# A change to a kernel

A Trainium2 kernel in raw Bass for eight cores. Each change is traced through the code before it is run; then its result is given, and at the end why.

## The inputs

From the reference program:

~~~python
kernel_name = 'mk_sandwich_d1_jaxref_2048_504ff4'
def setup_inputs(seed: int = 0):
    np.random.seed(seed)
    _w = jnp.asarray
    def _L0_attn_setup():
        import jax, jax.numpy as jnp
        import numpy as np
        NUM_HEADS = 16
        def _l2_normalize_complex(z):
            n = jnp.sqrt(jnp.sum(jnp.abs(z) ** 2, axis=-1, keepdims=True))
            return z / n
        key = jax.random.key(seed)
        k1, k2, k3, k4 = jax.random.split(key, 4)
        B, S, D = (4, 4096, 2048)
        scale = 1.0 / np.sqrt(D)
        return {'x': jax.random.normal(k1, (B, S, D), dtype=jnp.float32), 'W_q': jax.random.normal(k2, (D, D), dtype=jnp.float32) * scale, 'W_kv': jax.random.normal(k3, (D, D), dtype=jnp.float32) * scale, 'W_o': jax.random.normal(k4, (D, D), dtype=jnp.float32) * scale}
    _L0_attn_in = _L0_attn_setup()
    def _L0_ffn_setup():
        import jax, jax.numpy as jnp
        import numpy as np
        K = 2
        SCALING = 16.0 / 16.0
        key = jax.random.key(seed)
        ks = jax.random.split(key, 7)
        B, T, D, O, E, R = (2, 4096, 2048, 2048, 8, 16)
        return {'x': jax.random.normal(ks[0], (B, T, D), dtype=jnp.float32), 'W': jax.random.normal(ks[1], (O, D), dtype=jnp.float32) * (1.0 / np.sqrt(D)), 'b': jax.random.normal(ks[2], (O,), dtype=jnp.float32) * 0.02, 'lora_A': jax.random.normal(ks[3], (E, R, D), dtype=jnp.float32) * (1.0 / np.sqrt(D)), 'lora_B': jax.random.normal(ks[4], (E, O, R), dtype=jnp.float32) * 0.02, 'gate_w': jax.random.normal(ks[5], (E, D), dtype=jnp.float32) * 0.02, 'gate_b': jax.random.normal(ks[6], (E,), dtype=jnp.float32) * 0.02}
    _L0_ffn_in = _L0_ffn_setup()
    _d = {
        "L0_attn_x": _L0_attn_in["x"],
        "L0_attn_W_q": _L0_attn_in["W_q"],
        "L0_attn_W_kv": _L0_attn_in["W_kv"],
        "L0_attn_W_o": _L0_attn_in["W_o"],
        "L0_ffn_W": _L0_ffn_in["W"],
        "L0_ffn_b": _L0_ffn_in["b"],
        "L0_ffn_lora_A": _L0_ffn_in["lora_A"],
        "L0_ffn_lora_B": _L0_ffn_in["lora_B"],
        "L0_ffn_gate_w": _L0_ffn_in["gate_w"],
        "L0_ffn_gate_b": _L0_ffn_in["gate_b"],
    }
    _x0 = _d["L0_attn_x"]
    _d["L0_attn_x"] = jax.random.normal(jax.random.fold_in(jax.random.key(seed), 1), (8, 2048, 2048), dtype=_x0.dtype)
    del _x0
    return _d
~~~

## The kernel

This version passes the check below. Parts that the changes do not touch are left out, as marked.

~~~python
import numpy as np
import ml_dtypes
import concourse.bass as bass
import concourse.mybir as mybir
from concourse.bass_utils import run_bass_kernel_spmd
F32 = mybir.dt.float32
BF16 = mybir.dt.bfloat16
AF = mybir.ActivationFunctionType
ALU = mybir.AluOpType
D = 2048
S = 2048
NT = 16
HD = 128
NCH = 16
NSET = 16
EPS = 1e-5
NCORES = 8
BF = ml_dtypes.bfloat16
def _host_consts():
    j = np.arange(HD)
    f = np.arange(64)
    ang = 2.0 * np.pi * (np.outer(f, j) % HD) / HD
# ... lines 23 to 41 left out
def slot_of(s, b):
    return 2 * b + s if s < 2 else 8 + 4 * (s - 2) + b
SLOTS = [(i % 2, i // 2) for i in range(8)] + [(s, b) for s in range(2, NSET) for b in range(4)]
LAST = len(SLOTS) - 1
NPART = [8, 8, 8, 4]
# ... lines 47 to 52 left out
def fold_o_at(h):
    return 24 + 16 * (h // 2) + 8 + 4 * (h % 2)
FIRST_FOLDS = [4, 5, 6, 7, 0, 1, 2, 3, 4, 5, 6, 7, 4, 5, 6, 7]
NFOLD = 192
def fold_bank(n):
    return FIRST_FOLDS[n] if n < 16 else 4 + n % 3
def fold_before(n):
    for m in range(n - 1, -1, -1):
        if fold_bank(m) == fold_bank(n):
            return m
    return None
def by_dve(n):
    return n < 24 and n % 2 == 1
def copied_act(n):
    return n // 2 + 1 if n < 24 else n - 11
def copied_dve(n):
    return (n + 1) // 2
def raw_slot_w(s, a):
    return 2 * s + a if s < 2 else a
def raw_count_w(s):
    return 1 if s < 2 else s
def ybank(t, nn):
    return 2 * ((2 * t + nn // 2) % 3) + nn % 2
def fbank(t, nn):
    return 2 * ((2 * (NT + t) + nn // 2) % 3) + nn % 2
def build_nc():
    nc = bass.Bass("TRN2", target_bir_lowering=False,
                   dynamic_dma_scratch_size=16384)
    xt_d = nc.dram_tensor("xt", [4, 128, 8192], F32, kind="ExternalInput")
    x_d = nc.dram_tensor("x", [S, D], F32, kind="ExternalInput")
    wq_d = nc.dram_tensor("wq", [D, D], F32, kind="ExternalInput")
    wkv_d = nc.dram_tensor("wkv", [D, D], F32, kind="ExternalInput")
    wot_d = nc.dram_tensor("wot", [D, D], F32, kind="ExternalInput")
    wt_d = nc.dram_tensor("wt", [D, D], F32, kind="ExternalInput")
    agw_d = nc.dram_tensor("agw", [128, NCH * 136], F32, kind="ExternalInput")
    bbt_d = nc.dram_tensor("bbt", [128, D], F32, kind="ExternalInput")
    bias_d = nc.dram_tensor("bias", [128, D], F32, kind="ExternalInput")
    gb_d = nc.dram_tensor("gb", [128, 8], F32, kind="ExternalInput")
    phit_d = nc.dram_tensor("phit", [HD, HD], BF16, kind="ExternalInput")
    psi_d = nc.dram_tensor("psi", [HD, HD], BF16, kind="ExternalInput")
    bones_d = nc.dram_tensor("bones", [HD, HD], BF16, kind="ExternalInput")
    ident_d = nc.dram_tensor("ident", [HD, HD], BF16, kind="ExternalInput")
    sgn_d = nc.dram_tensor("sgn", [HD, 1], F32, kind="ExternalInput")
    x1s_d = nc.dram_tensor("x1s", [S, D], BF16, kind="Internal")
    wos_d = nc.dram_tensor("wos", [128, 4 * 8192], BF16, kind="Internal")
    out_d = nc.dram_tensor("out", [S, D], F32, kind="ExternalOutput")
    XT = nc.alloc_sbuf_tensor("XT", [128, 32768], BF16)
    VH = nc.alloc_sbuf_tensor("VH", [128, 32768], BF16)
    WK = nc.alloc_sbuf_tensor("WK", [128, 39936], BF16)
    XTF = XT.bitcast(F32)
    WKF = WK.bitcast(F32)
    PHIT = nc.alloc_sbuf_tensor("PHIT", [HD, HD], BF16)
    PSI = nc.alloc_sbuf_tensor("PSI", [HD, HD], BF16)
    BONES = nc.alloc_sbuf_tensor("BONES", [HD, HD], BF16)
    IDENT = nc.alloc_sbuf_tensor("IDENT", [HD, HD], BF16)
    SM = nc.alloc_sbuf_tensor("SM", [128, 144], F32)
    RAW = [WK[:, i * 2048:(i + 1) * 2048] for i in range(4)]
    WF = [WK[:, 8192 + i * 4096:8192 + (i + 1) * 4096] for i in range(3)]
    KT = WK[:, 20480:24576]
    QT = WK[:, 24576:28672]
    KT2 = VH[:, 10 * 2048:12 * 2048]
    KC = WK[:, 28672:32768]
    SQ2 = [WK[:, 32768 + i * 1536:32768 + i * 1536 + 1024] for i in range(2)]
    SQS = [WK[:, 33792 + i * 1536:33792 + i * 1536 + 512] for i in range(2)]
    LNT = [WKF[:, 17920 + i * 512:17920 + (i + 1) * 512] for i in range(2)]
    INV = [WK[:, 37888 + i * 512:37888 + (i + 1) * 512] for i in range(2)]
    T1A = VH[:, 14 * 2048:16 * 2048]
    T1B = WK[:, 0:4096]
    STG = [VH[:, 12 * 2048:13 * 2048], VH[:, 13 * 2048:14 * 2048]]
    AGW = WK[:, 28672:30848]
    BBT = WK[:, 30848:32896]
    X = [WK[:, 32896:34944], WK[:, 34944:36992]]
    XN = WK[:, 36992:39040]
    XAS = [WK[:, 39040 + i * 128:39040 + (i + 1) * 128] for i in range(2)]
    XAST = [WK[:, 39296 + i * 128:39296 + (i + 1) * 128] for i in range(2)]
    BIAS = XTF[:, 2048:4096]
    X1R = [XT[:, 8192 + i * 2048:8192 + (i + 1) * 2048] for i in range(3)]
    Y = [XTF[:, 7168 + i * 2048:7168 + (i + 1) * 2048] for i in range(3)]
    def wchunk(c, lo, hi):
        base = WK if c < 14 else XT
        off = c * 2048 if c < 14 else (c - 14) * 2048
        return base[:, off + lo:off + hi]
    SGN = SM[:, 0:1]
    EPSC = SM[:, 1:2]
    ZERO = SM[:, 2:3]
    SUM = [SM[:, 3 + i:4 + i] for i in range(2)]
    NMEAN = [SM[:, 5 + i:6 + i] for i in range(2)]
    ST = SM[:, 8:32]
    MV = SM[:, 32:34]
    LV = SM[:, 34:35]
    RS = SM[:, 35:36]
    NMR = SM[:, 36:37]
    ST3 = SM[:, 40:64]
    MV3 = SM[:, 64:66]
    LV3 = SM[:, 66:67]
    RS3 = SM[:, 67:68]
    GBB = SM[:, 72:80]
    LG = SM[:, 80:88]
    M8 = SM[:, 88:96]
    EX = SM[:, 96:104]
    W8 = SM[:, 104:112]
    NM1 = SM[:, 112:113]
    GS = SM[:, 113:114]
    GR = SM[:, 114:115]
    PS = nc.alloc_psum_tensor("PS", [128, 4096], F32)
    PSB = PS.bitcast(BF16)
    def bank(b, lo=0, hi=512):
        return PS[:, b * 512 + lo:b * 512 + hi]
    def spec(s):
# ... lines 162 to 164 left out
    def spec_block(s, b):
        return spec(s).rearrange("p (r t) -> p r t", r=2)[:, :, b * 512:(b + 1) * 512]
    def sem(name):
        return nc.alloc_semaphore(name)
# ... lines 169 to 176 left out
    d_agw, d_bbt, d_bias = sem("d_agw"), sem("d_bbt"), sem("d_bias")
    d_x1s = [sem("d_x1s%d" % i) for i in range(2)]
    d_x1r = [sem("d_x1r%d" % i) for i in range(3)]
    d_out = [sem("d_out%d" % i) for i in range(3)]
    d_fin = [sem("d_fin%d" % i) for i in range(4)]
    folded = sem("pe_folded")
    projected = sem("pe_projected")
    normed = sem("pe_normed")
    multiplied = sem("pe_multiplied")
    headed = sem("pe_headed")
    turned = sem("pe_turned")
    transposed = sem("pe_transposed")
    fed = sem("pe_fed")
    summed = sem("act_summed")
    copied_a = sem("act_copied")
    evacuated = sem("act_evacuated")
    logged = sem("act_logged")
# ... lines 194 to 196 left out
    rstd_f = sem("act_rstd_f")
    exped = sem("act_exped")
    xnt_copied = sem("act_xnt_copied")
    turned_out = sem("act_turned_out")
    shifted = sem("act_shifted")
    eps_set = sem("dve_eps_set")
    centered = sem("dve_centered")
    copied_d = sem("dve_copied")
    squared = sem("dve_squared")
# ... lines 206 to 210 left out
    x1_half = sem("dve_x1_half")
# ... lines 212 to 215 left out
    added = sem("dve_added")
    var_f = sem("dve_var_f")
    nmr_made = sem("dve_nmr_made")
    finished = sem("dve_finished")
    def gpsimd_program(e):
        def load_w(s, a):
            i = raw_slot_w(s, a)
            if s == 2:
                e.wait_ge(folded, fold_w_at(0, a) + 4)
            elif s > 2:
                e.wait_ge(folded, fold_w_at(s - 1, a) + 4)
            src = wkv_d if s % 2 == 0 else wq_d
            h = 2 * (s // 2) + a
            e.dma_start(RAW[i], src.ap()[h * 128:(h + 1) * 128, :]).then_inc(d_raw[i], 16)
        def load_o(h):
            i = 2 + h % 2
            e.wait_ge(folded, fold_w_at(1, h) + 4 if h < 2 else fold_o_at(h - 2) + 4)
            e.dma_start(RAW[i], wot_d.ap()[h * 128:(h + 1) * 128, :]).then_inc(d_raw[i], 16)
        def load_xt(b):
            w = 8192 // NPART[b]
            for k in range(NPART[b]):
                e.dma_start(XT[:, b * 8192 + k * w:b * 8192 + (k + 1) * w],
                            xt_d.ap()[b, :, k * w:(k + 1) * w]).then_inc(d_xt[b][k], 16)
        for s in range(2):
            for a in range(2):
                load_w(s, a)
        load_xt(0)
        load_xt(1)
        load_w(2, 0)
        load_w(2, 1)
        load_xt(2)
        load_xt(3)
        load_w(3, 0)
        load_w(3, 1)
        load_o(0)
        load_o(1)
        for s, b in SLOTS[8:]:
            if b < 2 and s + 2 < NSET:
                load_w(s + 2, b)
            if b >= 2 and s <= 8:
                load_o(2 * (s - 2) + b)
        e.wait_ge(vh_made, 16)
        e.wait_ge(projected, LAST + 1)
        e.wait_ge(normed, LAST + 1)
        e.wait_ge(inverted, LAST + 1)
        for t in range(2):
            e.dma_start(X[t], x_d.ap()[t * 128:(t + 1) * 128, :]).then_inc(d_x[t], 16)
        for t in range(1, NT):
            if t < 15:
                e.dma_start(wchunk(t - 1, 0, 2048),
                            wt_d.ap()[(t - 1) * 128:t * 128, :]).then_inc(d_w[t - 1], 16)
            if t == 14:
                e.dma_start(AGW, agw_d.ap()).then_inc(d_agw, 16)
            if t == 15:
                e.dma_start(BBT, bbt_d.ap()).then_inc(d_bbt, 16)
                e.wait_ge(multiplied, 4 * 15 + 1)
                for c in (14, 15):
                    e.dma_start(wchunk(c, 0, 2048),
                                wt_d.ap()[c * 128:(c + 1) * 128, :]).then_inc(d_w[c], 16)
            if t + 1 < NT:
                u = t + 1
                e.wait_ge(d_x1s[u % 2], 16 * (u // 2))
                e.wait_ge(xn_made, u - 1)
                e.dma_start(X[u % 2], x_d.ap()[u * 128:(u + 1) * 128, :]).then_inc(d_x[u % 2], 16)
    def sync_program(e):
# ... lines 281 to 298 left out
        for nn in range(4):
            e.wait_ge(projected, slot_of(15, nn) + 1)
            e.dma_start(XT[:, nn * 8192:(nn + 1) * 8192],
                        wos_d.ap()[:, nn * 8192:(nn + 1) * 8192]).then_inc(d_wo[nn], 16)
        def load_x1(t):
            e.wait_ge(d_x1s[t % 2], 16 * (t // 2 + 1))
            if t >= 3:
                e.wait_ge(finished, t - 2)
            e.dma_start(X1R[t % 3], x1s_d.ap()[t * 128:(t + 1) * 128, :]).then_inc(d_x1r[t % 3], 16)
        for t in range(NT):
            if t == 15:
                e.wait_ge(multiplied, 4 * 15 + 1)
                e.dma_start(BIAS, bias_d.ap()).then_inc(d_bias, 16)
                e.wait_ge(multiplied, 4 * 15 + 2)
                for k in range(3):
                    load_x1(k)
            e.wait_ge(x1_half, 2 * t + 2)
            e.dma_start(x1s_d.ap()[t * 128:(t + 1) * 128, :], X[t % 2]).then_inc(d_x1s[t % 2], 16)
        for t in range(NT - 1):
            e.wait_ge(finished, t + 1)
            e.dma_start(out_d.ap()[t * 128:(t + 1) * 128, :], Y[t % 3]).then_inc(d_out[t % 3], 16)
            if t + 3 < NT:
                load_x1(t + 3)
        for ch in range(4):
            cs = slice(ch * 512, (ch + 1) * 512)
            e.wait_ge(finished, 16 + ch)
            e.dma_start(out_d.ap()[15 * 128:16 * 128, cs], Y[0][:, cs]).then_inc(d_fin[ch], 16)
        for k in range(3):
            e.wait_ge(d_out[k], 16 * 5)
        for ch in range(4):
            e.wait_ge(d_fin[ch], 16)
    def scalar_program(e):
        def sum_raw(s, a):
            i = raw_slot_w(s, a)
            e.wait_ge(d_raw[i], 16 * raw_count_w(s))
            k = 2 * s + a
            e.activation(RAW[i], RAW[i], AF.Identity, accum_out=SUM[k % 2]).then_inc(summed, 1)
        def copy_w(s, a, g):
            n = fold_w_at(s, a) + g
# ... lines 338 to 341 left out
            dst = WF[s % 3].rearrange("p (c r a f) -> p c r a f", c=16, r=2, a=2)[:, 4 * g:4 * g + 4, :, a, :]
            e.activation(dst, src, AF.Identity).then_inc(copied_a, 1)
        def copy_o(h, nn):
            n = fold_o_at(h) + nn
# ... lines 346 to 349 left out
            e.activation(STG[h % 2][:, nn * 512:(nn + 1) * 512], bank(fold_bank(n)),
                         AF.Identity).then_inc(copied_a, 1)
        def evacuate(i):
            s, b = SLOTS[i]
# ... lines 354 to 433 left out
        def copy_xnt(t):
            for half in range(2):
                e.wait_ge(transposed, 2 * t + half + 1)
                dst = VH.rearrange("p (c n) -> p c n", c=16)[:, 8 * half:8 * half + 8, t * 128:(t + 1) * 128]
                src = PSB[:, (6 + half) * 1024:(7 + half) * 1024].rearrange("p (c n) -> p c n", c=8)
                e.activation(dst, src, AF.Identity).then_inc(xnt_copied, 1)
        for t in range(NT):
            e.wait_ge(var_y, t + 1)
            e.activation(LV, MV[:, 1:2], AF.Ln, bias=EPSC)
            e.drain()
            e.activation(RS, LV, AF.Exp, scale=-0.5).then_inc(rstd_y, 1)
            e.wait_ge(var_x, t + 1)
            e.activation(LV3, MV3[:, 1:2], AF.Ln, bias=EPSC)
            e.drain()
            e.activation(RS3, LV3, AF.Exp, scale=-0.5).then_inc(rstd_x, 1)
            if t < 15:
                copy_xnt(t)
        def gate(t):
            e.wait_ge(maxed, t + 1)
            e.activation(EX, LG, AF.Exp, bias=NM1).then_inc(exped, 1)
        def turn(t):
            e.wait_ge(turned, t + 1)
            if t >= 2:
                e.wait_ge(fed, 4 * (t - 2) + 4)
            e.activation(XAST[t % 2], PSB[:, 7 * 1024:7 * 1024 + 128], AF.Identity).then_inc(turned_out, 1)
        def rstd(t):
            e.wait_ge(var_f, t + 1)
            e.activation(LV, MV[:, 1:2], AF.Ln, bias=EPSC)
            e.drain()
            e.activation(RS, LV, AF.Exp, scale=-0.5).then_inc(rstd_f, 1)
        gate(0)
        turn(0)
        copy_xnt(15)
        for t in range(NT):
            if t + 1 < NT:
                gate(t + 1)
                turn(t + 1)
            rstd(t)
        e.wait_ge(nmr_made, 1)
        e.wait_ge(d_x1r[0], 16 * 6)
        for ch in range(1, 4):
            cs = slice(ch * 512, (ch + 1) * 512)
            e.activation(X1R[0][:, cs], X1R[0][:, cs], AF.Identity, bias=NMR).then_inc(shifted, 1)
    def vector_program(e):
        def center(s, a):
            i = raw_slot_w(s, a)
            k = 2 * s + a
            e.wait_ge(summed, k + 1)
            e.tensor_scalar_mul(NMEAN[k % 2], SUM[k % 2], -1.0 / D)
            e.drain()
            e.tensor_scalar(RAW[i], RAW[i], NMEAN[k % 2], None, ALU.add).then_inc(centered, 1)
        def copy_w(s, a, g):
            n = fold_w_at(s, a) + g
# ... lines 487 to 595 left out
        for t in range(NT):
# ... lines 597 to 616 left out
            e.drain()
            e.bn_aggr(MV3, ST3).then_inc(var_x, 1)
            e.wait_ge(rstd_x, t + 1)
            if t >= 1:
                e.wait_ge(transposed, 2 * t)
            e.tensor_scalar(XN, x, MV3[:, 0:1], RS3, ALU.subtract, ALU.mult).then_inc(xn_made, 1)
        def gate(t):
            e.wait_ge(headed, t + 1)
            if t == 0:
                e.wait_ge(d_gb, 16)
            e.tensor_add(LG, bank(6, 128, 136), GBB)
            e.drain()
            e.max(M8, LG)
            e.drain()
            e.tensor_scalar_mul(NM1, M8[:, 0:1], -1.0).then_inc(maxed, 1)
            e.wait_ge(exped, t + 1)
            e.scalar_tensor_tensor(W8, LG, M8[:, 1:2], EX, ALU.is_ge, ALU.mult, accum_out=GS)
            e.drain()
            e.reciprocal(GR, GS)
            e.drain()
            if t >= 2:
                e.wait_ge(turned, t - 1)
            e.scalar_tensor_tensor(XAS[t % 2].rearrange("p (a b) -> p a b", a=8),
                                   bank(6, 0, 128).rearrange("p (a b) -> p a b", a=8), GR,
                                   W8[:, :, None].broadcast_to([128, 8, 16]), ALU.mult,
                                   ALU.mult).then_inc(gated, 1)
        def add_bias(t, half):
            b0 = fbank(t, 2 * half)
            y = Y[t % 3][:, half * 1024:(half + 1) * 1024]
            e.wait_ge(fed, 4 * t + 2 * half + 2)
            if t == 0:
                e.wait_ge(d_bias, 16)
            if t >= 3:
                e.wait_ge(d_out[t % 3], 16 * (t // 3))
            e.tensor_add(y, PS[:, b0 * 512:(b0 + 2) * 512],
                         BIAS[:, half * 1024:(half + 1) * 1024]).then_inc(added, 1)
            e.drain()
            for k in range(2):
                ch = 2 * half + k
                e.bn_stats(ST[:, 6 * ch:6 * ch + 6], y[:, k * 512:(k + 1) * 512])
        def finish(t):
            y, x1 = Y[t % 3], X1R[t % 3]
            e.drain()
            e.bn_aggr(MV, ST).then_inc(var_f, 1)
            e.wait_ge(rstd_f, t + 1)
            e.scalar_tensor_tensor(NMR, MV[:, 0:1], -1.0, RS, ALU.mult, ALU.mult)
            e.drain()
            e.wait_ge(d_x1r[t % 3], 16 * (t // 3 + 1))
            e.tensor_scalar(x1, x1, NMR, None, ALU.add)
            e.drain()
            e.scalar_tensor_tensor(y, y, RS, x1, ALU.mult, ALU.add).then_inc(finished, 1)
        gate(0)
        for t in range(NT - 1):
            add_bias(t, 0)
            gate(t + 1)
            add_bias(t, 1)
            finish(t)
        add_bias(15, 0)
        y, x1 = Y[0], X1R[0]
        for ch in (2, 3):
            cs = slice(ch * 512, (ch + 1) * 512)
            e.wait_ge(fed, 4 * 15 + ch + 1)
            e.tensor_add(y[:, cs], bank(fbank(15, ch)), BIAS[:, cs])
            e.drain()
            e.bn_stats(ST[:, 6 * ch:6 * ch + 6], y[:, cs])
        e.drain()
        e.bn_aggr(MV, ST).then_inc(var_f, 1)
        e.wait_ge(rstd_f, 16)
        e.scalar_tensor_tensor(NMR, MV[:, 0:1], -1.0, RS, ALU.mult, ALU.mult).then_inc(nmr_made, 1)
        e.drain()
        e.wait_ge(d_x1r[0], 16 * 6)
        e.tensor_scalar(x1[:, 0:512], x1[:, 0:512], NMR, None, ALU.add)
        e.drain()
        for ch in range(4):
            cs = slice(ch * 512, (ch + 1) * 512)
            if ch > 0:
                e.wait_ge(shifted, ch)
            e.scalar_tensor_tensor(y[:, cs], y[:, cs], RS, x1[:, cs], ALU.mult, ALU.add).then_inc(finished, 1)
    def tensor_program(e):
        def free_fold_bank(n):
            m = fold_before(n)
            if m is None:
                return
            if by_dve(m):
                e.wait_ge(copied_d, copied_dve(m))
            else:
                e.wait_ge(copied_a, copied_act(m))
# ... lines 704 to 825 left out
        def transpose_xn(t):
            e.wait_ge(xn_made, t + 1)
            for half in range(2):
                if t == 15 and half == 0:
                    e.wait_ge(gated, 1)
                elif t == 15:
                    e.wait_ge(turned_out, 1)
                elif t >= 1:
                    e.wait_ge(xnt_copied, 2 * t - 1 + half)
                for k in range(8):
                    c = 8 * half + k
                    op = e.transpose(PSB[:, (6 + half) * 1024 + k * 128:(6 + half) * 1024 + (k + 1) * 128],
                                     XN[:, c * 128:(c + 1) * 128], IDENT[:, :])
                op.then_inc(transposed, 1)
# ... lines 840 to 857 left out
        for nn in range(1, 4):
            multiply(0, nn, [14, 15])
        for t in range(1, NT):
            for nn in range(4):
                u = 2 * t + nn // 2
                if u >= 3 and nn % 2 == 0:
                    e.wait_ge(x1_half, u - 2)
                if t == 1 and nn == 0:
                    multiply(1, 0, [14, 15])
# ... lines 867 to 872 left out
        def head(t):
            if t == 0:
                e.wait_ge(d_agw, 16)
                e.wait_ge(xnt_copied, 2 * 15)
            elif t == 1:
                e.wait_ge(xnt_copied, 2 * 16)
            else:
                e.wait_ge(gated, t)
            for c in range(NCH):
                op = e.matmul(bank(6, 0, 136), VH[:, c * 2048 + t * 128:c * 2048 + (t + 1) * 128],
                              AGW[:, c * 136:(c + 1) * 136], start=(c == 0), stop=(c == NCH - 1))
            op.then_inc(headed, 1)
        def turn(t):
            e.wait_ge(gated, t + 1)
            if t >= 2:
                e.wait_ge(turned_out, t)
            e.transpose(PSB[:, 7 * 1024:7 * 1024 + 128], XAS[t % 2], IDENT[:, :]).then_inc(turned, 1)
        def feed(t, nn):
            u = 2 * t + nn // 2
            if nn % 2 == 0:
                if u < 3:
                    e.wait_ge(x1_half, 30 + u)
                else:
                    e.wait_ge(added, u - 2)
            for c in range(NCH):
                if t == 0 and nn == 0:
                    e.wait_ge(d_w[c], 16)
                e.matmul(bank(fbank(t, nn)), VH[:, c * 2048 + t * 128:c * 2048 + (t + 1) * 128],
                         wchunk(c, nn * 512, (nn + 1) * 512), start=(c == 0), stop=False)
        def feed_low(t, nn):
            if nn == 0:
                e.wait_ge(turned_out, t + 1)
            if t == 0 and nn == 0:
                e.wait_ge(d_bbt, 16)
            e.matmul(bank(fbank(t, nn)), XAST[t % 2], BBT[:, nn * 512:(nn + 1) * 512],
                     start=False, stop=True).then_inc(fed, 1)
        e.wait_ge(xnt_copied, 2)
        feed(0, 0)
        feed(0, 1)
        head(0)
        feed(0, 2)
        turn(0)
        feed(0, 3)
        transpose_xn(15)
        feed(1, 0)
        for nn in range(4):
            feed_low(0, nn)
        head(1)
        feed(1, 1)
        turn(1)
        feed_low(1, 0)
        feed_low(1, 1)
        head(2)
        for nn in (2, 3):
            feed(1, nn)
            feed_low(1, nn)
        turn(2)
        for t in range(2, NT):
            for nn in range(4):
                feed(t, nn)
                feed_low(t, nn)
                if nn == 1 and t + 1 < NT:
                    head(t + 1)
            if t + 1 < NT:
                turn(t + 1)
    with nc.Block("main") as blk:
        @blk.sync
        def _(e):
            sync_program(e)
        @blk.gpsimd
        def _(e):
            gpsimd_program(e)
        @blk.scalar
        def _(e):
            scalar_program(e)
        @blk.vector
        def _(e):
            vector_program(e)
        @blk.tensor
        def _(e):
            tensor_program(e)
    return nc
_cached = {}
def _get_nc():
    if "nc" not in _cached:
        _cached["nc"] = build_nc()
    return _cached["nc"]
def make_in_maps(inputs):
    cs = _host_consts()
# ... lines 962 to 964 left out
    W = np.asarray(inputs["L0_ffn_W"], dtype=np.float32)
# ... lines 966 to 978 left out
    bias = np.ascontiguousarray(np.broadcast_to(b[None, :], (128, D)))
# ... lines 980 to 983 left out
    for core in range(NCORES):
# ... lines 985 to 998 left out
~~~

## The check

Each version is built for the chip and then run in the instruction-level simulator with its race detector on. The run must end, and the outputs must be finite and agree with the reference within bounds. A version can fail by a data race, a semaphore race, a deadlock, NaN or inf, wrong values, a read of memory that it has not written, or a refusal by the build. The simulator fills memory that was never written with NaN and refuses most reads of bytes that still belong to an earlier tile.

## Change 1, to the kernel above

~~~diff
--- before.py
+++ after.py
@@ -73,8 +73,15 @@
     return 1 if s < 2 else s
 def ybank(t, nn):
     return 2 * ((2 * t + nn // 2) % 3) + nn % 2
-def fbank(t, nn):
-    return 2 * ((2 * (NT + t) + nn // 2) % 3) + nn % 2
+NPLAIN = 4
+NPAIR = 6
+NGROUP = 2 * NPAIR
+def plain_half(t, k):
+    return 1 - k if t == NPLAIN - 1 else k
+def fbank(t, k):
+    return 2 * ((2 * (NT + t) + k) % 3)
+def xn_slot(t):
+    return t if t < 4 or t >= 14 else (t - 4) % 4
 def build_nc():
     nc = bass.Bass("TRN2", target_bir_lowering=False,
                    dynamic_dma_scratch_size=16384)
@@ -94,6 +101,7 @@
     ident_d = nc.dram_tensor("ident", [HD, HD], BF16, kind="ExternalInput")
     sgn_d = nc.dram_tensor("sgn", [HD, 1], F32, kind="ExternalInput")
     x1s_d = nc.dram_tensor("x1s", [S, D], BF16, kind="Internal")
+    xns_d = nc.dram_tensor("xns", [10, 128, D], BF16, kind="Internal")
     wos_d = nc.dram_tensor("wos", [128, 4 * 8192], BF16, kind="Internal")
     out_d = nc.dram_tensor("out", [S, D], F32, kind="ExternalOutput")
     XT = nc.alloc_sbuf_tensor("XT", [128, 32768], BF16)
@@ -124,10 +132,25 @@
     X = [WK[:, 32896:34944], WK[:, 34944:36992]]
     XN = WK[:, 36992:39040]
     XAS = [WK[:, 39040 + i * 128:39040 + (i + 1) * 128] for i in range(2)]
-    XAST = [WK[:, 39296 + i * 128:39296 + (i + 1) * 128] for i in range(2)]
+    XAST = [WK[:, 39296 + i * 128:39296 + (i + 1) * 128] for i in range(4)]
+    XDIF = [WK[:, 39808:39936], nc.alloc_sbuf_tensor("XDIF", [HD, HD], BF16)[:, :]]
     BIAS = XTF[:, 2048:4096]
     X1R = [XT[:, 8192 + i * 2048:8192 + (i + 1) * 2048] for i in range(3)]
-    Y = [XTF[:, 7168 + i * 2048:7168 + (i + 1) * 2048] for i in range(3)]
+    Y = [XTF[:, 7168 + i * 2048:7168 + (i + 1) * 2048] for i in range(4)]
+    def xn(t, c0=0, c1=NCH):
+        n = xn_slot(t) * 128
+        return VH.rearrange("p (c n) -> p c n", c=NCH)[:, c0:c1, n:n + 128]
+    def xsum(k):
+        n = (4 + (k - 1) // 2) * 128
+        r = 8 * ((k - 1) % 2)
+        return VH.rearrange("p (c n) -> p c n", c=NCH)[:, r:r + 8, n:n + 128]
+    def wsum(k, j):
+        if k == 4:
+            return WK[:, 32896 + j * 1024:33920 + j * 1024] if j < 6 else XT[:, 30720 + (j - 6) * 1024:31744 + (j - 6) * 1024]
+        if k == 3:
+            return wchunk(j, 1024, 2048)
+        row = (j if k == 1 else 8 + j) * 2048 + 768
+        return VH[:, row:row + 1024]
     def wchunk(c, lo, hi):
         base = WK if c < 14 else XT
         off = c * 2048 if c < 14 else (c - 14) * 2048
@@ -154,6 +177,7 @@
     NM1 = SM[:, 112:113]
     GS = SM[:, 113:114]
     GR = SM[:, 114:115]
+    NMR3 = SM[:, 115:116]
     PS = nc.alloc_psum_tensor("PS", [128, 4096], F32)
     PSB = PS.bitcast(BF16)
     def bank(b, lo=0, hi=512):
@@ -177,8 +201,10 @@
     d_agw, d_bbt, d_bias = sem("d_agw"), sem("d_bbt"), sem("d_bias")
     d_x1s = [sem("d_x1s%d" % i) for i in range(2)]
     d_x1r = [sem("d_x1r%d" % i) for i in range(3)]
-    d_out = [sem("d_out%d" % i) for i in range(3)]
-    d_fin = [sem("d_fin%d" % i) for i in range(4)]
+    d_out = [sem("d_out%d" % i) for i in range(4)]
+    d_fin = [sem("d_fin%d" % i) for i in range(8)]
+    d_spill = sem("d_spill")
+    d_xn = [sem("d_xn%d" % i) for i in range(4)]
     folded = sem("pe_folded")
     projected = sem("pe_projected")
     normed = sem("pe_normed")
@@ -187,6 +213,8 @@
     turned = sem("pe_turned")
     transposed = sem("pe_transposed")
     fed = sem("pe_fed")
+    p1_done, p2_done, p3_done, p4_done = sem("pe_p1"), sem("pe_p2"), sem("pe_p3"), sem("pe_p4")
+    p5_done, p6_done, p7_done, low_done = sem("pe_p5"), sem("pe_p6"), sem("pe_p7"), sem("pe_p5_low")
     summed = sem("act_summed")
     copied_a = sem("act_copied")
     evacuated = sem("act_evacuated")
@@ -199,6 +227,9 @@
     xnt_copied = sem("act_xnt_copied")
     turned_out = sem("act_turned_out")
     shifted = sem("act_shifted")
+    a_seeded, c_seeded, b_seeded = sem("act_a_seeded"), sem("act_c_seeded"), sem("act_b_seeded")
+    u2_kept, u3_kept = sem("act_u2_kept"), sem("act_u3_kept")
+    c11_out, c21_out = sem("act_c11_out"), sem("act_c21_out")
     eps_set = sem("dve_eps_set")
     centered = sem("dve_centered")
     copied_d = sem("dve_copied")
@@ -217,6 +248,17 @@
     var_f = sem("dve_var_f")
     nmr_made = sem("dve_nmr_made")
     finished = sem("dve_finished")
+    wsum_made = [None] + [sem("dve_wsum%d" % k) for k in range(1, 5)]
+    xsum_made = [None] + [sem("dve_xsum%d" % k) for k in range(1, 5)]
+    delta_made, xdif_made = sem("dve_delta_made"), sem("dve_xdif_made")
+    c22_made, c12_made = sem("dve_c22_made"), sem("dve_c12_made")
+    def alo(h):
+        return slice(h * 512, (h + 1) * 512)
+    def ahi(h):
+        return slice(1024 + h * 512, 1024 + (h + 1) * 512)
+    BANK_A, BANK_B, BANK_C = [2, 3], [0, 1], [4, 5]
+    def stored(t):
+        return 16 * (t // 4)
     def gpsimd_program(e):
         def load_w(s, a):
             i = raw_slot_w(s, a)
@@ -312,21 +354,42 @@
                 e.wait_ge(multiplied, 4 * 15 + 2)
                 for k in range(3):
                     load_x1(k)
+            if 4 <= t - 1 < 14:
+                e.wait_ge(xnt_copied, 2 * t)
+                e.dma_start(xns_d.ap()[t - 5].rearrange("p (c n) -> p c n", c=NCH),
+                            VH.rearrange("p (c n) -> p c n", c=NCH)[:, :, (t - 1) * 128:t * 128]).then_inc(d_spill, 16)
             e.wait_ge(x1_half, 2 * t + 2)
             e.dma_start(x1s_d.ap()[t * 128:(t + 1) * 128, :], X[t % 2]).then_inc(d_x1s[t % 2], 16)
-        for t in range(NT - 1):
+        def store_y(t):
             e.wait_ge(finished, t + 1)
-            e.dma_start(out_d.ap()[t * 128:(t + 1) * 128, :], Y[t % 3]).then_inc(d_out[t % 3], 16)
-            if t + 3 < NT:
-                load_x1(t + 3)
-        for ch in range(4):
+            e.dma_start(out_d.ap()[t * 128:(t + 1) * 128, :], Y[t % 4]).then_inc(d_out[t % 4], 16)
+        def load_xn(t):
+            e.dma_start(xn(t), xns_d.ap()[t - 4].rearrange("p (c n) -> p c n", c=NCH)).then_inc(d_xn[xn_slot(t)], 16)
+        e.wait_ge(d_spill, 160)
+        for t in range(NPLAIN):
+            e.wait_ge(fed, 4 * t + 4)
+            load_xn(t + 4)
+            store_y(t)
+            load_x1(t + 3)
+        for q in range(NPAIR):
+            t0, t1 = 4 + 2 * q, 5 + 2 * q
+            if q < 3:
+                e.wait_ge(p4_done, 2 * q + 2)
+                load_xn(t0 + 4)
+                load_xn(t1 + 4)
+            if q < NPAIR - 1:
+                for t in (t0, t1):
+                    store_y(t)
+                    if t + 3 < NT:
+                        load_x1(t + 3)
+        for n, (t, ch) in enumerate([(15, ch) for ch in range(4)] + [(14, ch) for ch in range(4)]):
             cs = slice(ch * 512, (ch + 1) * 512)
-            e.wait_ge(finished, 16 + ch)
-            e.dma_start(out_d.ap()[15 * 128:16 * 128, cs], Y[0][:, cs]).then_inc(d_fin[ch], 16)
-        for k in range(3):
-            e.wait_ge(d_out[k], 16 * 5)
-        for ch in range(4):
-            e.wait_ge(d_fin[ch], 16)
+            e.wait_ge(finished, 15 + n)
+            e.dma_start(out_d.ap()[t * 128:(t + 1) * 128, cs], Y[t % 4][:, cs]).then_inc(d_fin[n], 16)
+        for k in range(4):
+            e.wait_ge(d_out[k], 16 * (4 if k < 2 else 3))
+        for n in range(8):
+            e.wait_ge(d_fin[n], 16)
     def scalar_program(e):
         def sum_raw(s, a):
             i = raw_slot_w(s, a)
@@ -453,27 +516,81 @@
             e.activation(EX, LG, AF.Exp, bias=NM1).then_inc(exped, 1)
         def turn(t):
             e.wait_ge(turned, t + 1)
-            if t >= 2:
-                e.wait_ge(fed, 4 * (t - 2) + 4)
-            e.activation(XAST[t % 2], PSB[:, 7 * 1024:7 * 1024 + 128], AF.Identity).then_inc(turned_out, 1)
-        def rstd(t):
-            e.wait_ge(var_f, t + 1)
-            e.activation(LV, MV[:, 1:2], AF.Ln, bias=EPSC)
-            e.drain()
-            e.activation(RS, LV, AF.Exp, scale=-0.5).then_inc(rstd_f, 1)
+            if 4 <= t < 8:
+                e.wait_ge(fed, 4 * (t - 4) + 4)
+            elif t >= 8:
+                e.wait_ge(p3_done, 2 * ((t - 4) // 2 - 2) + 2)
+            e.activation(XAST[t % 4], PSB[:, 7 * 1024:7 * 1024 + 128], AF.Identity).then_inc(turned_out, 1)
+        def rstd(n, mv, lv, rs):
+            e.wait_ge(var_f, n)
+            e.activation(lv, mv[:, 1:2], AF.Ln, bias=EPSC)
+            e.drain()
+            e.activation(rs, lv, AF.Exp, scale=-0.5).then_inc(rstd_f, 1)
+        def seed_a(g):
+            e.activation(bank(BANK_A[g % 2]), BIAS[:, alo(g % 2)], AF.Identity).then_inc(a_seeded, 1)
+        def seed_c(g):
+            e.activation(bank(BANK_C[g % 2]), BIAS[:, ahi(g % 2)], AF.Identity).then_inc(c_seeded, 1)
+        def seed_b(g):
+            e.wait_ge(p1_done, g + 1)
+            e.activation(bank(BANK_B[g % 2]), bank(BANK_A[g % 2]), AF.Identity).then_inc(b_seeded, 1)
         gate(0)
         turn(0)
         copy_xnt(15)
-        for t in range(NT):
-            if t + 1 < NT:
-                gate(t + 1)
-                turn(t + 1)
-            rstd(t)
+        for t in range(NPLAIN):
+            gate(t + 1)
+            turn(t + 1)
+            if t < NPLAIN - 1:
+                rstd(t + 1, MV, LV, RS)
+        e.wait_ge(added, 6)
+        seed_a(0)
+        seed_a(1)
+        e.wait_ge(delta_made, 1)
+        seed_c(0)
+        seed_c(1)
+        gate(5)
+        e.wait_ge(added, 8)
+        seed_b(0)
+        rstd(4, MV, LV, RS)
+        for g in range(NGROUP):
+            q, h = g // 2, g % 2
+            t0, t1 = 4 + 2 * q, 5 + 2 * q
+            last = q == NPAIR - 1
+            e.wait_ge(p6_done, g + 1)
+            if h == 0:
+                if t0 >= 4:
+                    e.wait_ge(d_out[t0 % 4], stored(t0))
+                e.wait_ge(d_out[t1 % 4], stored(t1))
+            e.activation(Y[t0 % 4][:, ahi(h)], bank(BANK_B[g % 2]), AF.Identity).then_inc(u2_kept, 1)
+            if g == 0:
+                turn(5)
+            e.wait_ge(p2_done, g + 1)
+            e.activation(Y[t0 % 4][:, alo(h)], bank(BANK_A[g % 2]), AF.Identity).then_inc(c11_out, 1)
+            if g + 2 < NGROUP:
+                e.drain()
+                seed_a(g + 2)
+            e.wait_ge(p7_done, g + 1)
+            e.activation(Y[t1 % 4][:, ahi(h)], bank(BANK_B[g % 2]), AF.Identity).then_inc(u3_kept, 1)
+            if g + 1 < NGROUP:
+                seed_b(g + 1)
+            if not last:
+                gate(t0 + 2 + h)
+            e.wait_ge(p4_done, g + 1)
+            e.activation(Y[t1 % 4][:, alo(h)], bank(BANK_B[g % 2]), AF.Identity).then_inc(c21_out, 1)
+            if not last:
+                turn(t0 + 2 + h)
+            if g + 2 < NGROUP:
+                e.wait_ge(c12_made, g + 1)
+                seed_c(g + 2)
+            if h == 1 and not last:
+                rstd(t0 + 1, MV3, LV3, RS3)
+                rstd(t1 + 1, MV, LV, RS)
+        rstd(15, MV, LV, RS)
+        rstd(16, MV3, LV3, RS3)
         e.wait_ge(nmr_made, 1)
-        e.wait_ge(d_x1r[0], 16 * 6)
-        for ch in range(1, 4):
+        e.wait_ge(d_x1r[14 % 3], 16 * 5)
+        for ch in range(4):
             cs = slice(ch * 512, (ch + 1) * 512)
-            e.activation(X1R[0][:, cs], X1R[0][:, cs], AF.Identity, bias=NMR).then_inc(shifted, 1)
+            e.activation(X1R[14 % 3][:, cs], X1R[14 % 3][:, cs], AF.Identity, bias=NMR3).then_inc(shifted, 1)
     def vector_program(e):
         def center(s, a):
             i = raw_slot_w(s, a)
@@ -640,58 +757,168 @@
                                    bank(6, 0, 128).rearrange("p (a b) -> p a b", a=8), GR,
                                    W8[:, :, None].broadcast_to([128, 8, 16]), ALU.mult,
                                    ALU.mult).then_inc(gated, 1)
-        def add_bias(t, half):
-            b0 = fbank(t, 2 * half)
-            y = Y[t % 3][:, half * 1024:(half + 1) * 1024]
-            e.wait_ge(fed, 4 * t + 2 * half + 2)
+        def add_bias(t, k):
+            half = plain_half(t, k)
+            b0 = fbank(t, k)
+            y = Y[t % 4][:, half * 1024:(half + 1) * 1024]
+            e.wait_ge(fed, 4 * t + 2 * k + 2)
             if t == 0:
                 e.wait_ge(d_bias, 16)
-            if t >= 3:
-                e.wait_ge(d_out[t % 3], 16 * (t // 3))
             e.tensor_add(y, PS[:, b0 * 512:(b0 + 2) * 512],
                          BIAS[:, half * 1024:(half + 1) * 1024]).then_inc(added, 1)
             e.drain()
-            for k in range(2):
-                ch = 2 * half + k
-                e.bn_stats(ST[:, 6 * ch:6 * ch + 6], y[:, k * 512:(k + 1) * 512])
-        def finish(t):
-            y, x1 = Y[t % 3], X1R[t % 3]
+            for m in range(2):
+                ch = 2 * half + m
+                e.bn_stats(ST[:, 6 * ch:6 * ch + 6], y[:, m * 512:(m + 1) * 512])
+        def finish(t, st, mv, rs, nmr, nth):
+            y, x1 = Y[t % 4], X1R[t % 3]
+            e.wait_ge(rstd_f, nth)
+            e.scalar_tensor_tensor(nmr, mv[:, 0:1], -1.0, rs, ALU.mult, ALU.mult)
+            e.drain()
+            e.wait_ge(d_x1r[t % 3], 16 * (t // 3 + 1))
+            e.tensor_scalar(x1, x1, nmr, None, ALU.add)
+            e.drain()
+            e.scalar_tensor_tensor(y, y, rs, x1, ALU.mult, ALU.add).then_inc(finished, 1)
+        def wsum_1(j):
+            e.tensor_sub(wsum(1, j), wchunk(j, 1024, 2048), wchunk(j, 0, 1024)).then_inc(wsum_made[1], 1)
+        def wsum_2(j):
+            e.tensor_sub(wsum(2, j), wchunk(8 + j, 1024, 2048), wsum(1, j)).then_inc(wsum_made[2], 1)
+        def wsum_3(j):
+            e.tensor_sub(wsum(3, j), wchunk(8 + j, 1024, 2048), wchunk(j, 1024, 2048)).then_inc(wsum_made[3], 1)
+        def wsum_4(j):
+            e.tensor_sub(wsum(4, j), wchunk(8 + j, 0, 1024), wsum(2, j)).then_inc(wsum_made[4], 1)
+        def xsum_1(q):
+            if q < 5:
+                for t in (4 + 2 * q, 5 + 2 * q):
+                    e.wait_ge(d_xn[xn_slot(t)], 16 * ((t - 4) // 4 + 1))
+            else:
+                e.wait_ge(xnt_copied, 32)
+            t1 = 5 + 2 * q
+            e.tensor_add(xsum(1), xn(t1, 0, 8), xn(t1, 8, 16)).then_inc(xsum_made[1], 1)
+        def xsum_2(q):
+            e.tensor_sub(xsum(2), xsum(1), xn(4 + 2 * q, 0, 8)).then_inc(xsum_made[2], 1)
+        def xsum_3(q):
+            e.tensor_sub(xsum(3), xn(4 + 2 * q, 0, 8), xn(5 + 2 * q, 0, 8)).then_inc(xsum_made[3], 1)
+        def xsum_4(q):
+            e.tensor_sub(xsum(4), xn(4 + 2 * q, 8, 16), xsum(2)).then_inc(xsum_made[4], 1)
+        def stats(st, y, cs):
+            ch = cs.start // 512
+            e.bn_stats(st[:, 6 * ch:6 * ch + 6], y[:, cs])
+        gate(0)
+        for t in range(NPLAIN):
+            add_bias(t, 0)
+            if t == NPLAIN - 1:
+                e.drain()
+                e.tensor_sub(BIAS[:, 1024:2048], BIAS[:, 1024:2048], BIAS[:, 0:1024]).then_inc(delta_made, 1)
+            gate(t + 1)
+            if t == 0:
+                e.wait_ge(d_spill, 160)
+                for j in range(4):
+                    wsum_1(j)
+            if t == 1:
+                for j in range(3):
+                    wsum_2(j)
+            if t == 2:
+                for k in range(2):
+                    e.wait_ge(d_x1s[k], 16 * 8)
+                e.wait_ge(transposed, 32)
+                for j in range(3):
+                    wsum_4(j)
+            if t == 3:
+                e.drain()
+                xsum_1(0)
+                e.drain()
+                xsum_2(0)
+                xsum_3(0)
+                e.wait_ge(fed, 4 * t + 2)
+                for j in range(8):
+                    wsum_3(j)
+            add_bias(t, 1)
+            if t == 0:
+                for j in range(4, 8):
+                    wsum_1(j)
+                e.drain()
+            if t == 1:
+                for j in range(3, 8):
+                    wsum_2(j)
+                e.drain()
+            if t == 2:
+                for j in range(3, 8):
+                    wsum_4(j)
+            if t == 3:
+                e.drain()
+                xsum_4(0)
+                gate(5)
             e.drain()
             e.bn_aggr(MV, ST).then_inc(var_f, 1)
-            e.wait_ge(rstd_f, t + 1)
-            e.scalar_tensor_tensor(NMR, MV[:, 0:1], -1.0, RS, ALU.mult, ALU.mult)
-            e.drain()
-            e.wait_ge(d_x1r[t % 3], 16 * (t // 3 + 1))
-            e.tensor_scalar(x1, x1, NMR, None, ALU.add)
-            e.drain()
-            e.scalar_tensor_tensor(y, y, RS, x1, ALU.mult, ALU.add).then_inc(finished, 1)
-        gate(0)
-        for t in range(NT - 1):
-            add_bias(t, 0)
-            gate(t + 1)
-            add_bias(t, 1)
-            finish(t)
-        add_bias(15, 0)
-        y, x1 = Y[0], X1R[0]
-        for ch in (2, 3):
-            cs = slice(ch * 512, (ch + 1) * 512)
-            e.wait_ge(fed, 4 * 15 + ch + 1)
-            e.tensor_add(y[:, cs], bank(fbank(15, ch)), BIAS[:, cs])
-            e.drain()
-            e.bn_stats(ST[:, 6 * ch:6 * ch + 6], y[:, cs])
+            finish(t, ST, MV, RS, NMR, t + 1)
+        for g in range(NGROUP):
+            q, h = g // 2, g % 2
+            t0, t1 = 4 + 2 * q, 5 + 2 * q
+            last = q == NPAIR - 1
+            y0, y1 = Y[t0 % 4], Y[t1 % 4]
+            if h == 0:
+                e.wait_ge(turned_out, t1 + 1)
+                if q >= 2:
+                    e.wait_ge(p3_done, 2 * (q - 2) + 2)
+                e.tensor_sub(XDIF[q % 2], XAST[t0 % 4], XAST[t1 % 4]).then_inc(xdif_made, 1)
+            elif not last:
+                e.wait_ge(p5_done, g + 1)
+                xsum_1(q + 1)
+            e.wait_ge(u3_kept, g + 1)
+            e.wait_ge(low_done, g + 1)
+            e.tensor_add(y1[:, ahi(h)], y1[:, ahi(h)], bank(BANK_C[g % 2])).then_inc(c22_made, 1)
+            if h == 1 and not last:
+                e.wait_ge(p7_done, g + 1)
+                xsum_3(q + 1)
+            e.wait_ge(c11_out, g + 1)
+            stats(ST3, y0, alo(h))
+            stats(ST, y1, ahi(h))
+            if h == 1 and not last:
+                e.wait_ge(p6_done, g + 1)
+                e.drain()
+                xsum_2(q + 1)
+            if not last:
+                gate(t0 + 2 + h)
+            if last and h == 1:
+                e.wait_ge(c21_out, g + 1)
+                stats(ST, y1, alo(h))
+                e.drain()
+                e.bn_aggr(MV, ST).then_inc(var_f, 1)
+            e.wait_ge(p3_done, g + 1)
+            e.wait_ge(u2_kept, g + 1)
+            e.tensor_add(y0[:, ahi(h)], y0[:, ahi(h)], bank(BANK_C[g % 2])).then_inc(c12_made, 1)
+            if not (last and h == 1):
+                e.wait_ge(c21_out, g + 1)
+                stats(ST, y1, alo(h))
+            e.drain()
+            stats(ST3, y0, ahi(h))
+            if h == 0:
+                continue
+            if not last:
+                e.drain()
+                xsum_4(q + 1)
+                e.bn_aggr(MV3, ST3).then_inc(var_f, 1)
+                e.bn_aggr(MV, ST).then_inc(var_f, 1)
+                finish(t0, ST3, MV3, RS3, NMR3, t0 + 1)
+                finish(t1, ST, MV, RS, NMR, t1 + 1)
         e.drain()
-        e.bn_aggr(MV, ST).then_inc(var_f, 1)
-        e.wait_ge(rstd_f, 16)
-        e.scalar_tensor_tensor(NMR, MV[:, 0:1], -1.0, RS, ALU.mult, ALU.mult).then_inc(nmr_made, 1)
+        e.bn_aggr(MV3, ST3).then_inc(var_f, 1)
+        e.wait_ge(rstd_f, 15)
+        e.scalar_tensor_tensor(NMR, MV[:, 0:1], -1.0, RS, ALU.mult, ALU.mult)
         e.drain()
         e.wait_ge(d_x1r[0], 16 * 6)
-        e.tensor_scalar(x1[:, 0:512], x1[:, 0:512], NMR, None, ALU.add)
+        e.tensor_scalar(X1R[0], X1R[0], NMR, None, ALU.add)
+        e.wait_ge(rstd_f, 16)
+        e.scalar_tensor_tensor(NMR3, MV3[:, 0:1], -1.0, RS3, ALU.mult, ALU.mult).then_inc(nmr_made, 1)
         e.drain()
         for ch in range(4):
             cs = slice(ch * 512, (ch + 1) * 512)
-            if ch > 0:
-                e.wait_ge(shifted, ch)
-            e.scalar_tensor_tensor(y[:, cs], y[:, cs], RS, x1[:, cs], ALU.mult, ALU.add).then_inc(finished, 1)
+            e.scalar_tensor_tensor(Y[3][:, cs], Y[3][:, cs], RS, X1R[0][:, cs], ALU.mult, ALU.add).then_inc(finished, 1)
+        for ch in range(4):
+            cs = slice(ch * 512, (ch + 1) * 512)
+            e.wait_ge(shifted, ch + 1)
+            e.scalar_tensor_tensor(Y[2][:, cs], Y[2][:, cs], RS3, X1R[2][:, cs], ALU.mult, ALU.add).then_inc(finished, 1)
     def tensor_program(e):
         def free_fold_bank(n):
             m = fold_before(n)
@@ -878,8 +1105,10 @@
                 e.wait_ge(xnt_copied, 2 * 16)
             else:
                 e.wait_ge(gated, t)
+            if 4 <= t < 14:
+                e.wait_ge(d_xn[xn_slot(t)], 16 * ((t - 4) // 4 + 1))
             for c in range(NCH):
-                op = e.matmul(bank(6, 0, 136), VH[:, c * 2048 + t * 128:c * 2048 + (t + 1) * 128],
+                op = e.matmul(bank(6, 0, 136), xn(t, c, c + 1),
                               AGW[:, c * 136:(c + 1) * 136], start=(c == 0), stop=(c == NCH - 1))
             op.then_inc(headed, 1)
         def turn(t):
@@ -887,54 +1116,111 @@
             if t >= 2:
                 e.wait_ge(turned_out, t)
             e.transpose(PSB[:, 7 * 1024:7 * 1024 + 128], XAS[t % 2], IDENT[:, :]).then_inc(turned, 1)
-        def feed(t, nn):
-            u = 2 * t + nn // 2
-            if nn % 2 == 0:
-                if u < 3:
-                    e.wait_ge(x1_half, 30 + u)
-                else:
-                    e.wait_ge(added, u - 2)
+        def feed(t, nn, bk):
             for c in range(NCH):
                 if t == 0 and nn == 0:
                     e.wait_ge(d_w[c], 16)
-                e.matmul(bank(fbank(t, nn)), VH[:, c * 2048 + t * 128:c * 2048 + (t + 1) * 128],
-                         wchunk(c, nn * 512, (nn + 1) * 512), start=(c == 0), stop=False)
-        def feed_low(t, nn):
-            if nn == 0:
-                e.wait_ge(turned_out, t + 1)
-            if t == 0 and nn == 0:
-                e.wait_ge(d_bbt, 16)
-            e.matmul(bank(fbank(t, nn)), XAST[t % 2], BBT[:, nn * 512:(nn + 1) * 512],
+                e.matmul(bank(bk), xn(t, c, c + 1), wchunk(c, nn * 512, (nn + 1) * 512),
+                         start=(c == 0), stop=False)
+        def feed_low(t, nn, bk):
+            e.matmul(bank(bk), XAST[t % 4], BBT[:, nn * 512:(nn + 1) * 512],
                      start=False, stop=True).then_inc(fed, 1)
+        def plain_bank(t, k, m):
+            n = 2 * t + k
+            if m == 0:
+                if n < 3:
+                    e.wait_ge(x1_half, 30 + n)
+                else:
+                    e.wait_ge(added, n - 2)
+            return fbank(t, k) + m
         e.wait_ge(xnt_copied, 2)
-        feed(0, 0)
-        feed(0, 1)
+        feed(0, 0, plain_bank(0, 0, 0))
+        feed(0, 1, plain_bank(0, 0, 1))
         head(0)
-        feed(0, 2)
+        feed(0, 2, plain_bank(0, 1, 0))
         turn(0)
-        feed(0, 3)
+        feed(0, 3, plain_bank(0, 1, 1))
         transpose_xn(15)
-        feed(1, 0)
+        feed(1, 0, plain_bank(1, 0, 0))
+        e.wait_ge(turned_out, 1)
+        e.wait_ge(d_bbt, 16)
         for nn in range(4):
-            feed_low(0, nn)
+            feed_low(0, nn, fbank(0, nn // 2) + nn % 2)
         head(1)
-        feed(1, 1)
+        feed(1, 1, plain_bank(1, 0, 1))
         turn(1)
-        feed_low(1, 0)
-        feed_low(1, 1)
+        e.wait_ge(turned_out, 2)
+        feed_low(1, 0, fbank(1, 0))
+        feed_low(1, 1, fbank(1, 0) + 1)
         head(2)
-        for nn in (2, 3):
-            feed(1, nn)
-            feed_low(1, nn)
+        for m in range(2):
+            bk = plain_bank(1, 1, m)
+            feed(1, 2 + m, bk)
+            feed_low(1, 2 + m, bk)
         turn(2)
-        for t in range(2, NT):
-            for nn in range(4):
-                feed(t, nn)
-                feed_low(t, nn)
-                if nn == 1 and t + 1 < NT:
+        for t in range(2, NPLAIN):
+            for k in range(2):
+                for m in range(2):
+                    nn = 2 * plain_half(t, k) + m
+                    bk = plain_bank(t, k, m)
+                    feed(t, nn, bk)
+                    if k == 0 and m == 0:
+                        e.wait_ge(turned_out, t + 1)
+                    feed_low(t, nn, bk)
+                if k == 0:
                     head(t + 1)
-            if t + 1 < NT:
-                turn(t + 1)
+            turn(t + 1)
+        head(5)
+        def product(bk, lhs, rhs, done):
+            for j in range(8):
+                op = e.matmul(bank(bk), lhs[:, j:j + 1], rhs(j), start=False, stop=False, skip_group_check=True)
+            if done is not None:
+                op.then_inc(done, 1)
+        def low(bk, lhs, cs, done):
+            e.matmul(bank(bk), lhs, BBT[:, cs], start=False, stop=False, skip_group_check=True).then_inc(done, 1)
+        def p1(g):
+            t0, h = 4 + 2 * (g // 2), g % 2
+            e.wait_ge(a_seeded, g + 1)
+            product(BANK_A[h], xn(t0, 0, 8), lambda j: wchunk(j, h * 512, h * 512 + 512), p1_done)
+        p1(0)
+        for g in range(NGROUP):
+            q, h = g // 2, g % 2
+            t0, t1 = 4 + 2 * q, 5 + 2 * q
+            ba, bb, bc = BANK_A[h], BANK_B[h], BANK_C[h]
+            e.wait_ge(c_seeded, g + 1)
+            e.wait_ge(xsum_made[1], q + 1)
+            e.wait_ge(wsum_made[1], 8)
+            product(bc, xsum(1), lambda j: wsum(1, j)[:, alo(h)], p5_done)
+            e.wait_ge(b_seeded, g + 1)
+            e.wait_ge(xsum_made[2], q + 1)
+            e.wait_ge(wsum_made[2], 8)
+            product(bb, xsum(2), lambda j: wsum(2, j)[:, alo(h)], p6_done)
+            if g == 0:
+                turn(5)
+            product(ba, xn(t0, 8, 16), lambda j: wchunk(8 + j, h * 512, h * 512 + 512), None)
+            e.wait_ge(turned_out, t0 + 1)
+            low(ba, XAST[t0 % 4], alo(h), p2_done)
+            e.wait_ge(u2_kept, g + 1)
+            e.wait_ge(xsum_made[3], q + 1)
+            e.wait_ge(wsum_made[3], 8)
+            product(bb, xsum(3), lambda j: wsum(3, j)[:, alo(h)], p7_done)
+            e.wait_ge(turned_out, t1 + 1)
+            low(bc, XAST[t1 % 4], ahi(h), low_done)
+            if q < NPAIR - 1:
+                head(t0 + 2 + h)
+            if g + 1 < NGROUP:
+                p1(g + 1)
+            e.wait_ge(u3_kept, g + 1)
+            e.wait_ge(wsum_made[4], 8)
+            product(bb, xn(t1, 8, 16), lambda j: wsum(4, j)[:, alo(h)], None)
+            low(bb, XAST[t1 % 4], alo(h), p4_done)
+            e.wait_ge(c22_made, g + 1)
+            e.wait_ge(xsum_made[4], q + 1)
+            e.wait_ge(xdif_made, q + 1)
+            product(bc, xsum(4), lambda j: wchunk(8 + j, 1024 + h * 512, 1536 + h * 512), None)
+            low(bc, XDIF[q % 2], ahi(h), p3_done)
+            if q < NPAIR - 1:
+                turn(t0 + 2 + h)
     with nc.Block("main") as blk:
         @blk.sync
         def _(e):
~~~

### Trace

1. Hunks in order.
- Helpers: `fbank(t, k)` now gives a bank pair; `NPLAIN`, `NPAIR`, `plain_half`, `xn_slot` are added.
- Memory: DRAM `xns`; four `XAST`, two `XDIF`, four `Y`; views `xn`, `xsum`, `wsum`; `NMR3`.
- Semaphores: `d_out` has 4, `d_fin` 8, plus `d_spill`, `d_xn` and the p/seed/kept/made sets.
- Sync: spills tiles 4..13, reloads them into slots 0..3, new store order.
- Scalar: seeds banks 2,3 / 0,1 / 4,5 and copies products to `Y`.
- Vector: weight and activation sums, two adds per group, statistics in `ST` and `ST3`.
- Tensor: four plain tiles, then six pairs of seven products, accumulated with `start=False`.

2. Space. XT 65536 + VH 65536 + WK 79872 + four constants 1024 + SM 576 + XDIF 256 = 212800 bytes. The Trainium skill gives 224 KiB less 16 KiB, 212992. It fits, with little to spare. XAST[3] ends at 39808 and XDIF[0] ends at 39936, the end of WK. Y[3] is XT 26624..30720, and `wsum(4, 6..7)` is XT 30720..32768. No overlap.

3. VH columns. Slots 0..3 are 0..512, xsum 512..768, wsum 768..1792, and tiles 14, 15 the rest. Could wsum_1 overwrite an unspilled tile? Spills run for t=5..14, each after `e.wait_ge(xnt_copied, 2 * t)`. The vector queue has `e.wait_ge(d_spill, 160)`, which is ten DMAs of 16. Closed. Reload of tile 4 into slot 0 waits `fed` 4, and head(0) is earlier on the in-order tensor queue. Tile 8 waits `p4_done` 2; by then group 0's P3 has waited `xsum_made[4]`, so both tensor and vector reads of tile 4 are past. Slot counts for tiles 4, 8, 12 are 16, 32, 48, matching the waits.

4. Other weight sums. `wsum_4` overwrites X and XN: both `d_x1s` reach 16*8 and `transposed` reaches 32 first. `wsum_3` overwrites the high half of chunks 0..7 after `fed` 14. Tile 3 runs half 1 first through `plain_half`, so its high-half matmuls are finished. The chunks had landed, because feed(0,0) waits every `d_w` before the `fed` that the vector queue waits on.

5. Algebra. S1=A21+A22, S2=S1-A11, S3=A11-A21, S4=A12-S2; T1=B12-B11, T2=B22-T1, T3=B22-B12, T4=B21-T2. Bank A gives bias+P1+P2. Bank B gives bias+P1, +P6, +P7, +P4, which is C21 with T4's sign. Bank C starts from high bias minus low bias, adds P5 and low(t1), then P3 and low(t0-t1). Added to kept U3 and U2 these give C22 and C12. The values are right apart from bf16 rounding of the sums.

6. Seeds. The Trainium skill says matmuls without `first_mm` add only where the written bit is set, and ScalarE writes leave bits alone. Are the bits set? Each of banks 0..5 last had a 512-column feed with `start=(c == 0)`, which sets them for all columns. Last plain uses: banks 2,3 by t=2,k=1 (sixth add), 4,5 by t=3,k=0 (seventh), 0,1 by t=3,k=1 (eighth). The seeds wait `added` 6, `delta_made` (after add 7) and `added` 8. Closed.

7. Group 0. P5 waits c_seeded 1; P6 waits b_seeded 1, made after p1_done 1. turn(5) waits gated 6, from gate(5) in tile 3's vector trip; the scalar gate(5) sits before seed_b(0). P7 waits u2_kept 1, P4 waits u3_kept 1, P3 waits c22_made 1. Does the vector queue reach c22 without P3? It waits turned_out 6, u3_kept 1, low_done 1, all earlier than P3. No cycle.

8. Group 5 (q=2, h=1; t0=8). xsum_1(3) waits p5_done 6 and tiles 10, 11; they load after p4_done 4. head(11) waits gated 11, gate(10) having run in group 4. p1(6) waits a_seeded 7; initial two plus seed_a at groups 0..4 gives 7. Scalar turn(11) waits p3_done 2*((11-4)//2-2)+2 = 4. Closed.

9. Group 11. No head, gate or turn. `var_f` is 4+10=14, then 15 for MV and 16 for MV3, matching rstd(15) and rstd(16). `finished` is 14, then eight chunks; sync waits 15+n. Final d_out counts of 4, 4, 3, 3 match stores of tiles 0..13. X1R for tile 14 is slot 2 at 16*5, for tile 15 slot 0 at 16*6. Counts close.

10. Same-bank handover. Scalar copies C11 from bank A, drains, then seeds bank A. seed_b(g+1) reads the other A bank after p1_done g+2, and P2 of g+1 waits b_seeded. Bank C is read by vector after low_done, rewritten by tensor after c22_made, read again after p3_done and reseeded after c12_made. No two engines meet there.

11. Neighbours on the vector queue. In each group: `e.tensor_add(y1[:, ahi(h)], y1[:, ahi(h)], bank(BANK_C[g % 2])).then_inc(c22_made, 1)`, then `e.wait_ge(c11_out, g + 1)`, `stats(ST3, y0, alo(h))`, `stats(ST, y1, ahi(h))`. The last reads the very bytes just written, Y[1] columns 1024..1536 at g=0. Is there a drain or a wait implying the add completed? The queue holds none: in h=0 only the bn_stats of y0 lies between. `c11_out` is raised by scalar before `u3_kept`, so it does not depend on the add. At h=1 `p7_done` and xsum_3 come between, and p7_done also precedes the add. The drain for xsum_2 comes after this read, and nothing on this queue waits on `c22_made`.

12. Does vector issue order close it? The Trainium skill says the pipeline flush does not make a same-engine read-after-write safe, though on silicon one intervening vector op was measured to remove the stale read. So the value would probably be right, but a detector that asks for a drain or semaphore sees no edge. The kernel treats that as needed elsewhere: add_bias drains between add and bn_stats, the c12 add has `e.drain()` before `stats(ST3, y0, ahi(h))`, and xsum_1 to xsum_2 drains despite several operations between. Whether the detector credits an intervening operation is not printed.

13. Remaining same-queue chains: wsum_1 to wsum_2 and wsum_2 to wsum_4 cross drains, xsum_2 to xsum_4 too, and bn_aggr follows a drain. In the tail, NMR and X1R[0] are each followed by a drain before use, and NMR3 is used by scalar after `nmr_made`. Only the c22 statistics lack one.

14. Weighing. Layout, counts, algebra and handovers close. The one open place is the undrained read of `y1[:, ahi(h)]` after the c22 add, present on every schedule from group 0. The forecast is a data race reported there, with a pass the alternative if one intervening vector operation counts as order.

Verdict before the run: it fails with a data race (chance of passing: 45 in 100).

### Result

The version failed with a data race.

~~~text
RaceCondition: Single-core race (core 0)
READ(XT) without proper synchronization with prior op WRITE(XT) which is DVE instruction #689, but this READ is only synchronized with DVE instructions through #686.
Prior Instruction I-3372 : DVE TensorTensor out=[dt.float32@XT_set+10240:[[16384, 128], [1, 512]]] in=[dt.float32@XT_set+10240:[[16384, 128], [1, 512]], dt.float32@PS_set+2048:[[4096, 128], [1, 512]]] op=AluOpType.add  update:S[dve_c22_made]++1
Current Instruction I-3375 : DVE BNStats out=[dt.float32@SM_set+20:[[144, 128], [1, 6]]] in=[dt.float32@XT_set+10240:[[16384, 128], [1, 512]]] 
~~~

## Trying a fix

Step 11 found this fault. #689 (I-3372) is the group 0 `c22_made` add; `XT_set+10240` is Y[1] column 1024 and `PS_set+2048` is bank 4. I-3375 is `stats(ST, y1, ahi(h))`, writing `SM_set+20`, synchronized only through #686. One drain between them covers both halves.

~~~diff
--- before.py
+++ after.py
@@ -874,4 +874,5 @@
             e.wait_ge(c11_out, g + 1)
             stats(ST3, y0, alo(h))
+            e.drain()
             stats(ST, y1, ahi(h))
             if h == 1 and not last:
~~~

The drain completes the c22 add before its columns are read, in all twelve groups. It waits only for earlier Vector work, so it adds no cross-engine cycle and changes no count or space total. The c12 add, the activation sums, both `bn_aggr` calls and the tail already have drains or waits. What remains is a later race that the stop at group 0 hid, or bf16 rounding of the sums beyond the bounds. Chance of passing: 85 in 100.

The patched version passed the check.

The patched version passed, which confirms that the drain orders the `c22_made` add before its statistics read and the check found no second fault behind it; it was not run on a chip. It cures the fault: the program itself now waits for the add. It keeps the whole of the change.

## Why change 1 failed

The deciding rule comes from the message and the code's own drains: a vector read of a vector result needs a drain or a semaphore wait that implies the write, and an intervening vector operation does not count.

Before the change, `add_bias` had `e.drain()` between its add and its `bn_stats`. On a chip the Trainium skill measured one intervening vector operation to remove stale reads, and `stats(ST3, y0, alo(h))` always intervenes, so probably only the checker objects; not run.

The trace in hindsight. The forecast of a data race at that read was right, though it left 45 in 100 for a pass. Step 11 decided it: it named the pair and why `c11_out` does not order it. The result settles the doubt of steps 12 and 14: the detector does not credit an intervening vector operation. Step 13's "Only the c22 statistics lack one" fits the patched version, which passed with a single drain at that place. The counts of steps 2, 8 and 9 hold.

To carry over. When a fused add-and-statistics helper is split and reordered around other vector work, check that each statistics read, like any vector read of a vector result, still has after the write a drain or a semaphore wait that implies the write; an unrelated operation or wait in between is not order for the detector.
